# A change to a kernel

A Trainium2 kernel in raw Bass. Each change is traced through the code before it is run; then its result is given, and at the end why.

## The inputs

From the reference program:

~~~python
kernel_name = 'mk_recurrent_d1_jaxref_r8_2b962f'
~~~

The reference program's inputs, by name, type and shape:

~~~text
L0_attn_x: float32 [16, 256, 128]
L0_attn_wq: float32 [32, 4, 4]
L0_attn_wk: float32 [32, 4, 4]
L0_attn_wv: float32 [32, 4, 4]
L0_attn_wi: float32 [4, 384]
L0_attn_bi: float32 [4]
L0_attn_wf: float32 [4, 384]
L0_attn_bf: float32 [4]
L0_attn_ln_w: float32 [128]
L0_ffn_router_w: float32 [128, 8]
L0_ffn_router_b: float32 [8]
L0_ffn_w1: float32 [8, 128, 1024]
L0_ffn_b1: float32 [8, 1024]
L0_ffn_w2: float32 [8, 512, 128]
L0_ffn_b2: float32 [8, 128]
~~~

## The kernel

This version passes the check below. Parts that the changes do not touch are left out, as marked.

~~~python
from contextlib import ExitStack
import concourse.bass as bass
from concourse import mybir
F32 = mybir.dt.float32
F32R = mybir.dt.float32r
BF16 = mybir.dt.bfloat16
I32 = mybir.dt.int32
ALU = mybir.AluOpType
ACT = mybir.ActivationFunctionType
AX = mybir.AxisListType
P = 128
def mlstm_moe_block(nc, x, wq, wk, wv, wi, bi, wf, bf, ln_w, router_w, router_b, w1, b1, w2, b2, out):
    B, S, D = x.shape
    NTOK = B * S
    T = NTOK // P
    NH = bi.shape[0]
    DH = D // NH
    DA = DH + 1
    E = w1.shape[0]
    H2 = w1.shape[2]
    HID = H2 // 2
    HC = HID // P
    R = B * NH
    NBLK = T + E - 1
    WB = H2 + H2 // P
    NX = 4
    CH = 3
    DW = D + 1
    assert NBLK % CH == 0 and S == 2 * P and D == P and R == 64
    NCH = NBLK // CH
    XG = 4
    TG = T // XG
    LG = 2
    TL = T // LG
    DVE_Q = (5, 7)
    GROUPS = [(0, 4), (4, 4), (8, 4), (12, 4)]
    NPC = 8
    TP = T // NPC
    POOL_PIECES = (1, 3, 5)
    WARM = 16
    GT = 8
    EPS_LN = 1e-5
    EPS_N = 1e-8
    NL = E + 2 * NH
    BIG = 3.0e38
    xs_dram = nc.dram_tensor("xs_sorted", (NBLK * P, DW), F32).ap()
    y_dram = nc.dram_tensor("y_tokens", (NTOK, D), F32).ap()
# ... lines 48 to 51 left out
    with ctx:
        def sb(name, shape, dt=F32):
            return ctx.enter_context(nc.sbuf_tensor(name, shape, dt))
        def sem(name):
            return ctx.enter_context(nc.semaphore(name))
        x_sb = sb("x_sb", [P, T, D])
        xw = sb("xw", [P, T, DW])
        xn = xw[:, :, 0:D]
        yg = xn
        xnT = sb("xnT", [P, NTOK])
        u_all = sb("u_all", [P, T, NH, DA])
# ... lines 63 to 69 left out
        ident = sb("ident", [P, P])
        tril = sb("tril", [P, P], BF16)
        ones_bf = sb("ones_bf", [P, P], BF16)
# ... lines 73 to 88 left out
        rw_sb = sb("rw_sb", [P, NL])
        rb_sb = sb("rb_sb", [P, NL])
        gamma = sb("gamma", [P, D])
# ... lines 92 to 95 left out
        NR = 64
# ... lines 97 to 106 left out
        oh = sb("oh", [P, E, T], BF16)
# ... lines 108 to 138 left out
        va = sb("va", [P, 2, 2, NH, DA])
        vw = sb("vw", [P, 2, NH, DA])
        dm = sb("dm", [P, 2, 2, NH, P])
        cm = sb("cm", [P, 2, 2, NH, P])
        st = sb("st", [P, 2, NH, DA])
        ot = sb("ot", [P, NH, DA])
        sq = cm[:, 1, :, :, :].rearrange("p k h s -> p (k h s)").rearrange("p (t h d) -> p t h d", t=GT, h=NH)
        ssum = sb("ssum", [P, GT * NH])
        den = sb("den", [P, GT * NH])
        rden = sb("rden", [P, GT * NH])
        coef = sb("coef", [P, GT * NH])
        xsT = sb("xsT", [P, 2, P])
        sg = dm[:, 0, :, :, :]
        uT = dm[:, 1, :, :, :]
        b_f = dm[0:1, :, :, :, :].rearrange("p a k h s -> p (a k h s)")[:, 0:E * D]
        b_r = cm[0:1, :, :, :, :].rearrange("p a k h s -> p (a k h s)")[:, 0:E * D]
        bank = [ctx.enter_context(nc.psum_tensor(f"bank{i}", [P, 512], F32)) for i in range(8)]
        s_x = [sem(f"s_x{i}") for i in range(XG)]
        s_small = sem("s_small")
        s_const = sem("s_const")
        s_bp = sem("s_bp")
        s_xna = sem("s_xna")
        s_rs = sem("s_rs")
        s_ig = sem("s_ig")
# ... lines 163 to 168 left out
        s_wT = sem("s_wT")
        s_gw = sem("s_gw")
        s_xn = sem("s_xn")
        s_xT = sem("s_xT")
        s_xTe = sem("s_xTe")
        s_xTd = sem("s_xTd")
# ... lines 175 to 177 left out
        s_oh = sem("s_oh")
        s_cnt = sem("s_cnt")
# ... lines 180 to 183 left out
        s_prep = sem("s_prep")
# ... lines 185 to 218 left out
        s_yg = [sem(f"s_yg{i}") for i in range(NPC)]
        s_norm = sem("s_norm")
        s_sy = sem("s_sy")
        s_id = sem("s_id")
        s_fin = sem("s_fin")
        s_finp = sem("s_finp")
        s_prod = sem("s_prod")
        s_out = sem("s_out")
        NSMALL = 12
        block = ctx.enter_context(nc.Block())
        @block.sync
        def _(sp):
            for i in range(XG):
# ... lines 232 to 238 left out
            sp.dma_start(xs_dram.rearrange("(n p) d -> p n d", p=P),
                         pad_row[:, :].unsqueeze(1).to_broadcast([P, NBLK, DW])).then_inc(s_fill, 16)
            sp.wait_ge(s_scat, 16 * T)
            for c in range(NCH):
# ... lines 243 to 247 left out
            for i in range(NX):
                sp.wait_ge(s_yst[i], 16 * CH * len(range(i, NCH, NX)))
            for g in range(NPC):
                ts = slice(g * TP, (g + 1) * TP)
                sp.dma_start(yg[:, ts, :], y_t[:, ts, :]).then_inc(s_yg[g], 16)
            for g in range(NPC):
                ts = slice(g * TP, (g + 1) * TP)
                if g in POOL_PIECES:
                    sp.wait_ge(s_finp, POOL_PIECES.index(g) + 1)
                else:
                    sp.wait_ge(s_fin, len([i for i in range(g + 1) if i not in POOL_PIECES]))
                sp.dma_start(out_t[:, ts, :], yg[:, ts, :]).then_inc(s_out, 16)
            sp.wait_ge(s_out, 16 * NPC)
        @block.gpsimd
        def _(pool):
# ... lines 263 to 265 left out
            pool.iota(xw[:, :, D:DW].bitcast(I32), [[P, T], [0, 1]], base=0, channel_multiplier=1).then_inc(s_id, 1)
            pool.memset(ident[:, :], 0.0).then_inc(s_const, 1)
            pool.memset(block4[:, :], 1.0).then_inc(s_const, 1)
            pool.memset(head_mask[:, :, :], 1.0).then_inc(s_const, 1)
            pool.memset(pick_f[:, :], 0.0).then_inc(s_const, 1)
            pool.memset(tril[:, :], 1.0).then_inc(s_const, 1)
            pool.wait_ge(s_const, 5)
            pool.affine_select(out=ident[:, :], in_=ident[:, :], compare_op=ALU.not_equal, fill=1.0,
# ... lines 274 to 291 left out
            pool.iota(desc8[:, :], [[-1, E]], base=E, channel_multiplier=0,
                      allow_small_or_imprecise_dtypes=True).then_inc(s_const, 1)
            pool.iota(blk_start[:, :], [[P, NBLK]], base=0, channel_multiplier=0,
                      allow_small_or_imprecise_dtypes=True).then_inc(s_const, 1)
            pool.wait_ge(s_const, 16)
            pool.wait_ge(s_small, 16 * NSMALL)
            for n in range(3):
                pool.tensor_tensor(natbd[:, n, :].rearrange("p (g i) -> p g i", i=4),
                                   block4[:, :].rearrange("p (g i) -> p g i", i=4),
                                   nat[:, n, :].unsqueeze(1).to_broadcast([P, P // 4, 4]), ALU.mult).then_inc(s_nat, 1)
            pool.tensor_tensor(gates_w[:, :], gates_raw[:, 0:D], gates_raw[:, D:2 * D], ALU.add).then_inc(s_nat, 1)
            pool.wait_ge(s_nat, 4)
            pool.tensor_tensor(gates_raw[:, 0:D], gates_w[:, :], gates_raw[:, 2 * D:3 * D], ALU.add).then_inc(s_nat, 1)
            pool.tensor_copy(pick[:, :], pick_f[:, :]).then_inc(s_prep, 1)
            pool.tensor_scalar(gamma[:, :], gamma[:, :], 1.0, None, ALU.add).then_inc(s_prep, 1)
            pool.memset(va[:, :, :, :, DH:DA], 1.0).then_inc(s_ones, 1)
            pool.memset(qm[:, :, :, :], 0.0).then_inc(s_ones, 1)
            pool.wait_ge(s_small, 16 * NSMALL)
# ... lines 310 to 323 left out
            def batch_masks(b):
                pool.wait_ge(s_ve, b + 1)
                pool.wait_ge(s_tm, 1)
                if b >= 2:
                    pool.wait_ge(s_stp, b - 1)
                pool.tensor_tensor(vw[:, b % 2, :, :], va[:, b % 2, 0, :, :],
                                   tm[:, 3, NH * b:NH * (b + 1)].unsqueeze(2).to_broadcast([P, NH, DA]),
                                   ALU.mult).then_inc(s_vw, 1)
                for k in range(2):
                    pool.wait_ge(s_dm, 2 * b + k + 1)
                    d = dm[:, b % 2, k, :, :]
                    pool.affine_select(out=d, in_=d, compare_op=ALU.is_ge, fill=0.0, base=0,
                                       pattern=[[0, NH], [1, P]], channel_multiplier=-1).then_inc(s_dsel, 1)
            for b in range(B):
                batch_masks(b)
                if b == 1:
                    pool.wait_ge(s_fill, 16)
                    pool.wait_ge(s_pos, 1)
                if b >= 1:
                    for t in range(3 * (b - 1), min(3 * b, T)):
                        pool.indirect_dma_start(xs_dram, bass.IndirectOffsetOnAxis(ap=pos[:, t:t + 1], axis=0),
                                                xw[:, t, :], None).then_inc(s_scat, 16)
            for j in range(NBLK):
                pool.wait_ge(s_ye, j + 1)
                pool.indirect_dma_start(y_dram, bass.IndirectOffsetOnAxis(
                    ap=xs_sb[:, j // CH % NX, j % CH, D:DW].bitcast(I32), axis=0),
                    ys_sb[:, j // CH % 2, j % CH, :], None, bounds_check=NTOK - 1, oob_is_err=False).then_inc(s_yst[j // CH % NX], 16)
            for g in POOL_PIECES:
                y = yg[:, g * TP:(g + 1) * TP, :]
                pool.wait_ge(s_prod, g + 1)
                pool.tensor_tensor(y, y, x_sb[:, g * TP:(g + 1) * TP, :], ALU.add).then_inc(s_finp, 1)
        @block.scalar
        def _(act):
            for n, w in enumerate((wq, wk, wv)):
                act.dma_start(nat[:, n, :], w.rearrange("h o i -> (h o) i")).then_inc(s_small, 16)
            act.dma_start(rw_sb[:, 0:E], router_w).then_inc(s_small, 16)
            act.dma_start(gates_raw[0:NH, :], wf).then_inc(s_small, 16)
            act.dma_start(gates_raw[NH:2 * NH, :], wi).then_inc(s_small, 16)
            for n, v in ((0, router_b), (E, bf), (E + NH, bi)):
                act.dma_start(rb_sb[:, n:n + v.shape[0]], v.partition_broadcast(P)).then_inc(s_small, 16)
            act.dma_start(gamma[:, :], ln_w.partition_broadcast(P)).then_inc(s_small, 16)
            act.dma_start(b1_nat[:, :], b1.rearrange("e (c p) -> (e c) p", p=P)).then_inc(s_small, 16)
            act.dma_start(b_f, b2.rearrange("e d -> (e d)").unsqueeze(0)).then_inc(s_small, 16)
            act.wait_ge(s_zero, 1)
            act.activation(w_row[:, :], zeros[0:R, 0:P], ACT.Exp).then_inc(s_abs, 1)
            act.wait_ge(s_abs, 1)
            for g in range(LG):
                act.wait_ge(s_rs, g + 1)
                for t in range(g * TL + 1, (g + 1) * TL, 2):
                    act.activation(xn[:, t, :], x_sb[:, t, :], ACT.Identity, scale=rstd[:, t:t + 1],
                                   bias=nmr[:, t:t + 1]).then_inc(s_xna, 1)
                    if t % 4 == 3 and t // 4 >= 1 and t // 4 - 1 not in DVE_Q:
                        q = t // 4 - 1
                        act.wait_ge(s_xT, q + 1)
                        act.activation(xnT[:, q * 512:(q + 1) * 512], bank[q % 2][:, :], ACT.Copy).then_inc(s_xTe, 1)
            act.wait_ge(s_gp, 1)
            act.activation(ga[:, :], bank[6][0:R, 0:S], ACT.Abs).then_inc(s_abs, 1)
            act.wait_ge(s_abs, 2)
            act.activation(gb[:, :], ga[:, :], ACT.Exp, scale=-1.0).then_inc(s_u, 1)
            act.activation(ig[:, :], bank[6][R:2 * R, 0:S], ACT.Copy).then_inc(s_ig, 1)
            act.wait_ge(s_w, 1)
            act.activation(lf[:, :], gc[:, :], ACT.Ln).then_inc(s_ln, 1)
            def evac_qk(b):
                act.wait_ge(s_qkp, b + 1)
                if b >= 2:
                    act.wait_ge(s_o, b - 1)
                for h in range(NH):
                    hs = slice(h * DH, (h + 1) * DH)
                    act.activation(qm[hs, b % 2, h, :], bank[0][hs, 0:S], ACT.Copy)
                act.activation(q1[:, b % 2, :], bank[0][:, P:S], ACT.Copy).then_inc(s_qke, 1)
            def decay(b):
                act.wait_ge(s_mb, b + 1)
                act.wait_ge(s_tm, 1)
                if b >= 2:
                    act.wait_ge(s_cm, 2 * (b - 1))
                for k in range(2):
                    for h in range(NH):
                        src = bank[2 + h // 2][:, (h % 2) * S + k * P:(h % 2) * S + (k + 1) * P]
                        last = act.activation(dm[:, b % 2, k, h, :], src, ACT.Exp,
                                              bias=tm[:, k, NH * b + h:NH * b + h + 1])
                    last.then_inc(s_dm, 1)
            def attention():
                evac_qk(0)
                act.wait_ge(s_mm, 1)
                act.activation(w_row[:, :], gg[:, 0:P], ACT.Exp, bias=nm[:, P - 1:P]).then_inc(s_rows, 1)
                act.activation(eo_row[:, :], mm[:, P:S], ACT.Exp, scale=-1.0, bias=mm[:, P - 1:P]).then_inc(s_rows, 1)
                act.activation(fl_row[:, :], ga[:, :], ACT.Exp, scale=-1.0).then_inc(s_rows, 1)
                decay(0)
                for b in range(B):
                    if b + 1 < B:
                        evac_qk(b + 1)
                        decay(b + 1)
# ... lines 416 to 418 left out
            def copy_w(j):
                e = act.value_load(bexp_i[0:1, j:j + 1], min_val=0, max_val=E - 1)
                if j >= 2:
                    act.wait_ge(s_uu, j - 1)
                act.activation(wc[:, j % 2, HID:WB], w1_sb[:, bass.ds(e, 1), HID:WB], ACT.Copy).then_inc(s_wc, 1)
            act.wait_ge(s_w1, 16 * E)
            act.wait_ge(s_rs, LG)
            act.wait_ge(s_bexp, 1)
            copy_w(0)
            for j in range(NBLK + 1):
                if j < NBLK:
# ... lines 430 to 433 left out
                    for c in range(HC):
                        last = act.activation(sg[:, j % 2, c, :], bank[2 * (j % 2) + 1][:, c * P:(c + 1) * P], ACT.Sigmoid,
                                              bias=wc[:, j % 2, H2 + HC + c:H2 + HC + c + 1])
                    last.then_inc(s_th, 1)
                    if j + 1 < NBLK:
                        copy_w(j + 1)
# ... lines 440 to 445 left out
        def _(dve):
            chain = [0]
            def link(ins, fill=None):
                chain[0] += 1
                ins.then_inc(s_chain, 1)
                if fill:
                    nxt = next(fill, None)
                    if nxt is not None:
                        chain[0] += 1
                        nxt.then_inc(s_chain, 1)
                dve.wait_ge(s_chain, chain[0])
            def rsqrt_steps(v, n):
                a, b, y, y2 = ra[:, 0:n], rb_[:, 0:n], ry[:, 0:n], ry2[:, 0:n]
                yield dve.tensor_scalar(a.bitcast(I32), v.bitcast(I32), 1, None, ALU.logical_shift_right)
                yield dve.tensor_scalar(y.bitcast(I32), a.bitcast(I32), -1.0, float(0x5F3759DF), ALU.mult, ALU.add)
                for _ in range(3):
                    yield dve.tensor_tensor(a, y, y, ALU.mult)
                    yield dve.scalar_tensor_tensor(b, a, -0.5, v, ALU.mult, ALU.mult)
                    yield dve.scalar_tensor_tensor(y2, b, 1.5, y, ALU.add, ALU.mult)
                    y, y2 = y2, y
                return y
            def tile_stats(g):
                for t in range(g * TL, (g + 1) * TL):
                    if t % TG == 0:
                        dve.wait_ge(s_x[t // TG], 16)
                    yield dve.bn_stats(stats[:, t, :], x_sb[:, t, :])
            def weights():
                dve.wait_ge(s_wT, 1)
                dve.wait_ge(s_prep, 2)
                yield dve.tensor_scalar(wqk[:, :], bank[4][:, 0:P], float(DH) ** -0.5, None, ALU.mult)
                yield dve.tensor_copy(wbd[:, :], bank[4][:, P:2 * P])
                yield dve.tensor_copy(rw_sb[:, E:NL], bank[4][:, 2 * P:2 * P + 2 * NH])
                yield dve.tensor_reduce(vmean[:, :], wbd[:, :].rearrange("p (h d) -> p h d", h=NH), AX.X, ALU.add)
                yield dve.tensor_scalar(vmean[:, :], vmean[:, :], -1.0 / DH, None, ALU.mult)
                yield dve.tensor_tensor(wvc[:, :].rearrange("p (h d) -> p h d", h=NH),
                                        wbd[:, :].rearrange("p (h d) -> p h d", h=NH),
                                        vmean[:, :].unsqueeze(2).to_broadcast([P, NH, DH]), ALU.add)
                yield dve.tensor_copy(w1_sb[:, :, H2:WB], bank[5][:, 0:E * (WB - H2)].rearrange("p (e c) -> p e c", e=E))
# ... lines 484 to 486 left out
            for g in range(LG):
# ... lines 488 to 493 left out
                y = ry2[:, 0:TL]
                for ins in rsqrt_steps(veps[:, 0:TL], TL):
                    link(ins, fill)
                link(dve.tensor_copy(rstd[:, gs], y), fill)
                dve.scalar_tensor_tensor(nmr[:, gs], mv[:, gs, 0], -1.0, rstd[:, gs], ALU.mult, ALU.mult).then_inc(s_rs, 1)
                dve.wait_ge(s_rs, g + 1)
                for t in range(g * TL, (g + 1) * TL, 2):
                    dve.tensor_scalar(xn[:, t, :], x_sb[:, t, :], rstd[:, t:t + 1], nmr[:, t:t + 1],
                                      ALU.mult, ALU.add).then_inc(s_xn, 1)
                for ins in fill:
                    link(ins)
            for q in DVE_Q:
                dve.wait_ge(s_xT, q + 1)
                dve.tensor_copy(xnT[:, q * 512:(q + 1) * 512], bank[q % 2][:, :]).then_inc(s_xTd, 1)
            dve.wait_ge(s_lg, 1)
            for k in range(2):
                dve.tensor_tensor(gtok[:, k, :, :, :].rearrange("p y b h -> p b y h"),
                                  bank[2][:, :].rearrange("p (b k c) -> p k b c", k=2, c=NL)[:, k, :, E:NL]
                                  .rearrange("p b (y h) -> p b y h", h=NH),
                                  rb_sb[:, E:NL].rearrange("p (y h) -> p y h", h=NH).unsqueeze(1).to_broadcast([P, B, 2, NH]),
                                  ALU.add).then_inc(s_gt, 1)
            def route():
                yield dve.tensor_tensor(lg[:, :, :], bank[2][:, :].rearrange("p (t c) -> p t c", c=NL)[:, :, 0:E],
                                        rb_sb[:, 0:E].unsqueeze(1).to_broadcast([P, T, E]), ALU.add)
                yield dve.tensor_reduce(rmax[:, :], lg[:, :, :], AX.X, ALU.max)
                yield dve.tensor_tensor(r1[:, :, :], lg[:, :, :], rmax[:, :].unsqueeze(2).to_broadcast([P, T, E]), ALU.is_equal)
                yield dve.tensor_tensor(lg[:, :, :], r1[:, :, :], desc8[:, :].unsqueeze(1).to_broadcast([P, T, E]), ALU.mult)
                yield dve.tensor_reduce(rmax[:, :], lg[:, :, :], AX.X, ALU.max)
# ... lines 522 to 529 left out
            dve.tensor_tensor(oh[:, :, :].rearrange("p e t -> p t e"), rmax[:, :].unsqueeze(2).to_broadcast([P, T, E]),
                              desc8[:, :].unsqueeze(1).to_broadcast([P, T, E]), ALU.is_equal).then_inc(s_oh, 1)
            dve.wait_ge(s_ln, 1)
            dve.wait_ge(s_w, 1)
# ... lines 534 to 537 left out
            def counts():
                dve.wait_ge(s_cnt, 1)
                yield dve.tensor_copy(cnt[:, :, :], bank[3][:, 0:E * T].rearrange("p (e t) -> p e t", e=E))
                yield dve.tensor_copy(pos3[:, :, :], bank[3][:, E * T:2 * E * T].rearrange("p (e t) -> p e t", e=E))
# ... lines 542 to 554 left out
            def routing(part):
                flat = "p e t -> p (e t)"
                if part == 0:
                    link(dve.tensor_tensor_scan(csum[:, :, :].rearrange(flat), cnt[:, :, :].rearrange(flat),
                                                zeros[:, 0:E * T], 0.0, ALU.add, ALU.add))
                    link(dve.tensor_reduce(ecount[:, :], cnt[:, :, :], AX.X, ALU.add))
                if part == 1:
                    link(dve.tensor_scalar(ecount_i[:, :], ecount[:, :], float(P - 1), None, ALU.add))
                    link(dve.tensor_scalar(epad_i[:, :], ecount_i[:, :], 7, 7, ALU.logical_shift_right, ALU.logical_shift_left))
                    link(dve.tensor_copy(epad[:, :], epad_i[:, :]))
                    link(dve.tensor_tensor_scan(eend[:, :], epad[:, :], zeros[:, 0:E], 0.0, ALU.add, ALU.add))
                    link(dve.tensor_tensor(edelta[:, :], eend[:, :], epad[:, :], ALU.subtract))
                    link(dve.tensor_tensor(edelta[:, :], edelta[:, :], csum[:, :, T - 1], ALU.subtract))
                    link(dve.tensor_tensor(edelta[:, :], edelta[:, :], ecount[:, :], ALU.add))
                    link(dve.tensor_tensor(csum[:, :, :], csum[:, :, :], cnt[:, :, :], ALU.subtract))
                    link(dve.tensor_tensor(csum[:, :, :], csum[:, :, :], edelta[:, :].unsqueeze(2).to_broadcast([P, E, T]), ALU.add))
                    link(dve.tensor_tensor(pos3[:, :, :], pos3[:, :, :], csum[:, :, :], ALU.add))
                    link(dve.tensor_tensor(pos3[:, :, :], pos3[:, :, :], oh[:, :, :], ALU.mult))
                    link(dve.tensor_reduce(posf[:, :], pos3[:, :, :].rearrange("p e t -> p t e"), AX.X, ALU.add))
                    dve.tensor_copy(pos[:, :], posf[:, :]).then_inc(s_pos, 1)
                if part == 2:
                    link(dve.tensor_tensor(bcmp[:, :, :], blk_start[:, :].unsqueeze(2).to_broadcast([P, NBLK, E]),
                                           eend[:, :].unsqueeze(1).to_broadcast([P, NBLK, E]), ALU.is_ge))
                    link(dve.tensor_reduce(bexp[:, :], bcmp[:, :, :], AX.X, ALU.add))
                    link(dve.tensor_scalar(bexp[:, :], bexp[:, :], float(E - 1), None, ALU.min))
                    dve.tensor_copy(bexp_i[:, :], bexp[:, :]).then_inc(s_bexp, 1)
            def evac_v(b):
                dve.wait_ge(s_vp, b + 1)
                if b >= 2:
                    dve.wait_ge(s_o, b - 1)
                    dve.wait_ge(s_vw, b - 1)
                dve.tensor_copy(va[:, b % 2, :, :, 0:DH],
                                bank[1][:, 0:2 * P].rearrange("p (k h d) -> p k h d", k=2, d=DH)).then_inc(s_ve, 1)
            def scores(b):
                for k in range(2):
                    dve.wait_ge(s_sc, 2 * b + k + 1)
                    dve.wait_ge(s_dsel, 2 * b + k + 1)
                    if b >= 2:
                        dve.wait_ge(s_o, b - 1)
                    dve.tensor_tensor(cm[:, b % 2, k, :, :], dm[:, b % 2, k, :, :],
                                      bank[4 + k][:, :].rearrange("p (h s) -> p h s", h=NH), ALU.mult).then_inc(s_cm, 1)
            def state(b):
                dve.wait_ge(s_stp, b + 1)
                if b >= 2:
                    dve.wait_ge(s_o, b - 1)
                dve.tensor_tensor(st[:, b % 2, :, :], head_mask[:, :, :],
                                  bank[6][:, 0:NH * DA].rearrange("p (h d) -> p h d", h=NH), ALU.mult).then_inc(s_st, 1)
            def outputs(b):
                dve.wait_ge(s_o, b + 1)
                hd = "p (h d) -> p h d"
                n = NH * DA
                dve.tensor_copy(u_all[:, 2 * b, :, :], bank[7][:, 0:n].rearrange(hd, h=NH))
                link(dve.tensor_tensor(ot[:, :, :], bank[7][:, 2 * n:3 * n].rearrange(hd, h=NH),
                                       tm[:, 2, NH * b:NH * (b + 1)].unsqueeze(2).to_broadcast([P, NH, DA]), ALU.mult))
                dve.tensor_tensor(u_all[:, 2 * b + 1, :, :], ot[:, :, :], bank[7][:, n:2 * n].rearrange(hd, h=NH),
                                  ALU.add).then_inc(s_oe, 1)
            def attention():
                evac_v(0)
                for b in range(B):
                    state(b)
                    scores(b)
                    if b + 1 < B:
                        evac_v(b + 1)
                    outputs(b)
                    if b in (0, 1, 2):
                        routing(b)
            def normalise(g):
                b0, nb = GROUPS[g]
                nt = 2 * nb
                n = nt * NH
                uv = u_all[:, 2 * b0:2 * b0 + nt, :, 0:DH]
                rs = u_all[:, 2 * b0:2 * b0 + nt, :, DH]
                dve.wait_ge(s_oe, b0 + nb)
                yield dve.tensor_tensor(sq[:, 0:nt, :, :], uv, uv, ALU.mult)
                yield dve.tensor_reduce(ssum[:, 0:n], sq[:, 0:nt, :, :], AX.X, ALU.add)
                d4 = den[:, 0:n].rearrange("p (b k h) -> p b k h", k=2, h=NH)
                yield dve.scalar_tensor_tensor(den[:, 0:n].rearrange("p (t h) -> p t h", h=NH), rs, -1.0, rs, ALU.mult, ALU.max)
                yield dve.tensor_tensor(d4, d4, tm[:, 4:6, b0 * NH:(b0 + nb) * NH].rearrange("p k (b h) -> p b k h", h=NH), ALU.max)
                yield dve.tensor_scalar(den[:, 0:n], den[:, 0:n], EPS_N, None, ALU.add)
                yield dve.reciprocal(rden[:, 0:n], den[:, 0:n])
                yield dve.scalar_tensor_tensor(ssum[:, 0:n], ssum[:, 0:n], 1.0 / DH, rden[:, 0:n], ALU.mult, ALU.mult)
                yield dve.tensor_tensor(ssum[:, 0:n], ssum[:, 0:n], rden[:, 0:n], ALU.mult)
                yield dve.tensor_scalar(veps[:, 0:n], ssum[:, 0:n], EPS_LN, None, ALU.add)
                y = yield from rsqrt_steps(veps[:, 0:n], n)
                yield dve.tensor_tensor(coef[:, 0:n], y, rden[:, 0:n], ALU.mult)
                yield dve.tensor_tensor(sq[:, 0:nt, :, :], uv,
                                        coef[:, 0:n].rearrange("p (t h) -> p t h", h=NH).unsqueeze(3).to_broadcast([P, nt, NH, DH]), ALU.mult)
                yield dve.tensor_tensor(uv, sq[:, 0:nt, :, :],
                                        gamma[:, :].rearrange("p (h d) -> p h d", h=NH).unsqueeze(1).to_broadcast([P, nt, NH, DH]), ALU.mult)
            def normalise_all(groups):
                for g in groups:
                    yield from normalise(g)
            def step(steps, count=1):
                for _ in range(count):
                    dve.wait_ge(s_norm, norms[0])
                    ins = next(steps, None)
                    if ins is None:
                        return False
                    norms[0] += 1
                    ins.then_inc(s_norm, 1)
                return True
            norms = [0]
            def finish():
                for g in range(NPC):
                    ts = slice(g * TP, (g + 1) * TP)
                    y = yg[:, ts, :]
                    hd = "p t (h d) -> p t h d"
                    dve.wait_ge(s_yg[g], 16)
                    dve.tensor_tensor(y.rearrange(hd, h=NH), y.rearrange(hd, h=NH), u_all[:, ts, :, 0:DH],
                                      ALU.mult).then_inc(s_prod, 1)
                    if g not in POOL_PIECES:
                        dve.wait_ge(s_prod, g + 1)
                        dve.tensor_tensor(y, y, x_sb[:, ts, :], ALU.add).then_inc(s_fin, 1)
            attention()
            def evac_xs(j):
                dve.wait_ge(s_xsp, j + 1)
                if j >= 2:
                    dve.wait_ge(s_h, j - 1)
                dve.tensor_copy(xsT[:, j % 2, :], bank[4][:, 0:P]).then_inc(s_xse, 1)
            def product(j):
                dve.wait_ge(s_th, j + 1)
                dve.wait_ge(s_h, j + 1)
                if j >= 2:
                    dve.wait_ge(s_yp, j - 1)
                for c in range(HC):
                    last = dve.scalar_tensor_tensor(uT[:, j % 2, c, :], bank[2 * (j % 2)][:, c * P:(c + 1) * P],
                                                    wc[:, j % 2, H2 + c:H2 + c + 1], sg[:, j % 2, c, :], ALU.add, ALU.mult)
                last.then_inc(s_uu, 1)
            def evac_y(j):
                dve.wait_ge(s_sy, j + 1)
                c = j // CH - 2
                if c >= 0 and j % CH == 0:
                    dve.wait_ge(s_yst[c % NX], 16 * CH * (c // NX + 1))
                dve.tensor_tensor(ys_sb[:, (j // CH) % 2, j % CH, :], sy[:, j % 2, :], bank[6 + j % 2][:, 0:D], ALU.mult).then_inc(s_ye, 1)
            def copy_w(j):
                e = dve.value_load(bexp_i[0:1, j:j + 1], min_val=0, max_val=E - 1)
                if j >= 2:
                    dve.wait_ge(s_h, j - 1)
                dve.tensor_copy(wc[:, j % 2, 0:HID], w1_sb[:, bass.ds(e, 1), 0:HID]).then_inc(s_wv, 1)
# ... lines 694 to 713 left out
        def _(pe):
            def evacuated(q):
                if q in DVE_Q:
                    pe.wait_ge(s_xTd, DVE_Q.index(q) + 1)
                else:
                    pe.wait_ge(s_xTe, len([i for i in range(q + 1) if i not in DVE_Q]))
            def transposes(q):
                pe.wait_ge(s_xn, 2 * (q + 1))
                pe.wait_ge(s_xna, 2 * (q + 1))
                if q >= 2:
                    evacuated(q - 2)
                for i in range(4):
                    last = pe.transpose(bank[q % 2][:, i * P:(i + 1) * P], xn[:, 4 * q + i, :], ident[:, :])
                last.then_inc(s_xT, 1)
            def logits(q):
                evacuated(q)
                for t in range(4 * q, 4 * q + 4):
                    last = pe.matmul(bank[2][:, t * NL:(t + 1) * NL], xnT[:, t * P:(t + 1) * P], rw_sb[:, :],
                                     start=True, stop=True)
                if q == T // 4 - 1:
                    last.then_inc(s_lg, 1)
            pe.wait_ge(s_zero, 1)
            pe.wait_ge(s_x[XG - 1], 16)
# ... lines 737 to 741 left out
            pe.matmul(bank[4][:, 0:P], natbd[:, 0, :], natbd[:, 1, :], start=True, stop=True)
            pe.transpose(bank[4][:, P:2 * P], natbd[:, 2, :], ident[:, :])
            pe.transpose(bank[4][:, 2 * P:2 * P + 2 * NH], gates_raw[:, 0:D], ident[0:2 * NH, 0:2 * NH])
            pe.transpose(bank[5][:, 0:E * (WB - H2)], b1_nat[:, :], ident[0:E * (WB - H2), 0:E * (WB - H2)]).then_inc(s_wT, 1)
            for q in range(T // 4):
                transposes(q)
                if q >= T // 8:
                    if q == T // 8:
                        pe.wait_ge(s_rs, LG)
                    logits(q - T // 8)
            for q in range(T // 8, T // 4):
                logits(q)
            for k in range(2):
                pe.wait_ge(s_gt, k + 1)
                last = pe.transpose(bank[6][:, k * P:(k + 1) * P], gtok[:, k, :, :, :].rearrange("p y b h -> p (y b h)"), ident[:, :])
            last.then_inc(s_gp, 1)
            pe.wait_ge(s_oh, 1)
            ohf = oh[:, :, :].rearrange("p e t -> p (e t)")
            pe.matmul(bank[3][:, 0:E * T], ones_bf[:, :], ohf, start=True, stop=True)
            pe.matmul(bank[3][:, E * T:2 * E * T], tril[:, :], ohf, start=True, stop=True).then_inc(s_cnt, 1)
            def project(b):
                xb = xnT[:, b * S:(b + 1) * S]
                if b >= 1:
                    pe.wait_ge(s_qke, b)
                pe.matmul(bank[0][:, 0:S], wqk[:, :], xb, start=True, stop=True).then_inc(s_qkp, 1)
                if b >= 1:
                    pe.wait_ge(s_ve, b)
                for k in range(2):
                    last = pe.matmul(bank[1][:, k * P:(k + 1) * P], xnT[:, b * S + k * P:b * S + (k + 1) * P], wvc[:, :],
                                     start=True, stop=True)
                last.then_inc(s_vp, 1)
            def broadcast(b):
                if b >= 1:
                    pe.wait_ge(s_dm, 2 * b)
                for h in range(NH):
                    r = NH * b + h
                    last = pe.matmul(bank[2 + h // 2][:, (h % 2) * S:(h % 2 + 1) * S],
                                     pick[:, r:r + 1].to_broadcast([P, P]), nm2[:, :], start=True, stop=True)
                last.then_inc(s_mb, 1)
            def scores(b):
                pe.wait_ge(s_qke, b + 1)
                if b >= 1:
                    pe.wait_ge(s_cm, 2 * b)
                for k in range(2):
                    pe.matmul(bank[4 + k][:, :], xnT[:, b * S + k * P:b * S + (k + 1) * P],
                              qm[:, b % 2, :, k * P:(k + 1) * P], start=True, stop=True).then_inc(s_sc, 1)
            def attention():
                project(0)
                scores(0)
                pe.wait_ge(s_mm, 1)
                broadcast(0)
                pe.wait_ge(s_rows, 3)
                idr = ident[0:R, 0:R]
                for n, v in enumerate((gg[:, 0:P], gg[:, P:S], eo_row[:, :], w_row[:, :], fl_row[:, 0:P], fl_row[:, P:S])):
                    last = pe.transpose(bank[7][:, n * R:(n + 1) * R], v, idr)
                last.then_inc(s_tmp, 1)
                pe.wait_ge(s_tm, 1)
                for b in range(B):
                    if b >= 1:
                        scores(b)
                    pe.wait_ge(s_vw, b + 1)
                    if b >= 1:
                        pe.wait_ge(s_st, b)
                    pe.matmul(bank[6][:, 0:NH * DA], xn[:, 2 * b, :],
                              vw[:, b % 2, :, :].rearrange("p h d -> p (h d)"), start=True, stop=True).then_inc(s_stp, 1)
                    if b + 1 < B:
                        project(b + 1)
                        broadcast(b + 1)
                    if b >= 1:
                        pe.wait_ge(s_oe, b)
                    n = NH * DA
                    for k in range(2):
                        pe.wait_ge(s_cm, 2 * b + k + 1)
                        for h in range(NH):
                            pe.matmul(bank[7][:, k * n + h * DA:k * n + (h + 1) * DA], cm[:, b % 2, k, h, :],
                                      va[:, b % 2, k, h, :], start=True, stop=True)
                    pe.wait_ge(s_st, b + 1)
                    pe.matmul(bank[7][:, 2 * n:3 * n], q1[:, b % 2, :],
                              st[:, b % 2, :, :].rearrange("p h d -> p (h d)"), start=True, stop=True).then_inc(s_o, 1)
            pe.wait_ge(s_ones, 2)
            attention()
            def rowsT(j):
                if j % CH == 0:
                    pe.wait_ge(s_xs[j // CH % NX], 16 * (j // CH // NX + 1))
                if j >= 1:
                    pe.wait_ge(s_xse, j)
                pe.transpose(bank[4][:, 0:P], xs_sb[:, j // CH % NX, j % CH, 0:D], ident[:, :]).then_inc(s_xsp, 1)
            def hidden(j):
                pe.wait_ge(s_xse, j + 1)
# ... lines 831 to 833 left out
                for k, done in ((1, s_hg), (0, s_h)):
                    if k == 0:
                        pe.wait_ge(s_wv, j + 1)
                    for c in range(HC):
                        m = (k * HC + c) * P
                        last = pe.matmul(bank[2 * (j % 2) + k][:, c * P:(c + 1) * P], wc[:, j % 2, m:m + P],
                                         xsT[:, j % 2, :], start=True, stop=True)
                    last.then_inc(done, 1)
            def down(j, e):
                pe.wait_ge(s_uu, j + 1)
                if j >= 2:
                    pe.wait_ge(s_ye, j - 1)
                yb = bank[6 + j % 2][:, 0:D]
                pe.matmul(yb, ones_bf[0:65, :], b_parts[0:65, bass.ds(e * D, D)], start=True, stop=False)
                for c in range(HC):
                    last = pe.matmul(yb, uT[:, j % 2, c, :], w2_sb[:, bass.ds(e * (HC * D) + c * D, D)],
                                     start=False, stop=(c == HC - 1))
                last.then_inc(s_yp, 1)
            pe.wait_ge(s_w2, 16)
            pe.wait_ge(s_bp, 7)
# ... lines 854 to 862 left out
_INS = ["L0_attn_x", "L0_attn_wq", "L0_attn_wk", "L0_attn_wv", "L0_attn_wi", "L0_attn_bi", "L0_attn_wf", "L0_attn_bf",
        "L0_attn_ln_w", "L0_ffn_router_w", "L0_ffn_router_b", "L0_ffn_w1", "L0_ffn_b1", "L0_ffn_w2", "L0_ffn_b2"]
def kernel(**inputs):
# ... lines 866 to 871 left out
    for name in _INS:
        a = _np.ascontiguousarray(inputs[name])
        arrays[f"in_{name}"] = a
        args.append(nc.dram_tensor(f"in_{name}", a.shape, _mybir.dt.from_np(a.dtype), kind="ExternalInput").ap())
    shape = tuple(inputs["L0_attn_x"].shape)
    out = nc.dram_tensor("out_x", shape, _mybir.dt.float32, kind="ExternalOutput").ap()
# ... lines 878 to 881 left out
~~~

## The check

Each version is built for the chip and then run in the instruction-level simulator with its race detector on. The run must end, and the outputs must be finite and agree with the reference within bounds. A version can fail by a data race, a semaphore race, a deadlock, NaN or inf, wrong values, a read of memory that it has not written, or a refusal by the build. The simulator fills memory that was never written with NaN and refuses most reads of bytes that still belong to an earlier tile. The race detector takes semaphore waits and drains, with what follows from them, as order. Queue order serves between TensorE's matmuls and transposes, except in the row-tile case below; on another engine it does not order a compute instruction's write after an earlier compute instruction's read, whatever the distance. It also counts as data races, when nothing orders them, two engines on one PSUM bank and 32-partition quadrant, reads included; two matmuls from different row tiles of one tiling mode into one bank and quadrant; and two Pool instructions in which different Q7 cores both read or both write the same 16 partitions, the cores being counted from each operand's start partition. A wait on an engine's compute instruction covers its earlier compute instructions. Most reads of SBUF or PSUM bytes last written under another tensor's name are refused, padding included.

## Change 1, to the kernel above

~~~diff
--- before.py
+++ after.py
@@ -38,6 +38,8 @@
     TP = T // NPC
     POOL_PIECES = (1, 3, 5)
     WARM = 16
+    NSTEPS = 26
+    GAMMA_AT = (9, 18, 27, 36)
     GT = 8
     EPS_LN = 1e-5
     EPS_N = 1e-8
@@ -142,7 +144,8 @@
         cm = sb("cm", [P, 2, 2, NH, P])
         st = sb("st", [P, 2, NH, DA])
         ot = sb("ot", [P, NH, DA])
-        sq = cm[:, 1, :, :, :].rearrange("p k h s -> p (k h s)").rearrange("p (t h d) -> p t h d", t=GT, h=NH)
+        sqs = [cm[:, i, :, :, :].rearrange("p k h s -> p (k h s)").rearrange("p (t h d) -> p t h d", t=GT, h=NH)
+               for i in range(2)]
         ssum = sb("ssum", [P, GT * NH])
         den = sb("den", [P, GT * NH])
         rden = sb("rden", [P, GT * NH])
@@ -153,6 +156,7 @@
         b_f = dm[0:1, :, :, :, :].rearrange("p a k h s -> p (a k h s)")[:, 0:E * D]
         b_r = cm[0:1, :, :, :, :].rearrange("p a k h s -> p (a k h s)")[:, 0:E * D]
         bank = [ctx.enter_context(nc.psum_tensor(f"bank{i}", [P, 512], F32)) for i in range(8)]
+        xT_bank = [bank[i] for i in (0, 1, 3, 7)]
         s_x = [sem(f"s_x{i}") for i in range(XG)]
         s_small = sem("s_small")
         s_const = sem("s_const")
@@ -222,6 +226,7 @@
         s_id = sem("s_id")
         s_fin = sem("s_fin")
         s_finp = sem("s_finp")
+        s_gam = sem("s_gam")
         s_prod = sem("s_prod")
         s_out = sem("s_out")
         NSMALL = 12
@@ -336,11 +341,11 @@
                                        pattern=[[0, NH], [1, P]], channel_multiplier=-1).then_inc(s_dsel, 1)
             for b in range(B):
                 batch_masks(b)
-                if b == 1:
+                if b == 3:
                     pool.wait_ge(s_fill, 16)
                     pool.wait_ge(s_pos, 1)
-                if b >= 1:
-                    for t in range(3 * (b - 1), min(3 * b, T)):
+                if b >= 3:
+                    for t in range(3 * (b - 3), min(3 * (b - 2), T)):
                         pool.indirect_dma_start(xs_dram, bass.IndirectOffsetOnAxis(ap=pos[:, t:t + 1], axis=0),
                                                 xw[:, t, :], None).then_inc(s_scat, 16)
             for j in range(NBLK):
@@ -348,6 +353,13 @@
                 pool.indirect_dma_start(y_dram, bass.IndirectOffsetOnAxis(
                     ap=xs_sb[:, j // CH % NX, j % CH, D:DW].bitcast(I32), axis=0),
                     ys_sb[:, j // CH % 2, j % CH, :], None, bounds_check=NTOK - 1, oob_is_err=False).then_inc(s_yst[j // CH % NX], 16)
+                if j in GAMMA_AT:
+                    g = GAMMA_AT.index(j)
+                    b0, nb = GROUPS[g]
+                    pool.wait_ge(s_norm, NSTEPS * (g + 1))
+                    pool.tensor_tensor(u_all[:, 2 * b0:2 * (b0 + nb), :, 0:DH], sqs[g % 2],
+                                       gamma[:, :].rearrange("p (h d) -> p h d", h=NH).unsqueeze(1).to_broadcast([P, GT, NH, DH]),
+                                       ALU.mult).then_inc(s_gam, 1)
             for g in POOL_PIECES:
                 y = yg[:, g * TP:(g + 1) * TP, :]
                 pool.wait_ge(s_prod, g + 1)
@@ -375,7 +387,7 @@
                     if t % 4 == 3 and t // 4 >= 1 and t // 4 - 1 not in DVE_Q:
                         q = t // 4 - 1
                         act.wait_ge(s_xT, q + 1)
-                        act.activation(xnT[:, q * 512:(q + 1) * 512], bank[q % 2][:, :], ACT.Copy).then_inc(s_xTe, 1)
+                        act.activation(xnT[:, q * 512:(q + 1) * 512], xT_bank[q % 4][:, :], ACT.Copy).then_inc(s_xTe, 1)
             act.wait_ge(s_gp, 1)
             act.activation(ga[:, :], bank[6][0:R, 0:S], ACT.Abs).then_inc(s_abs, 1)
             act.wait_ge(s_abs, 2)
@@ -470,11 +482,8 @@
                         dve.wait_ge(s_x[t // TG], 16)
                     yield dve.bn_stats(stats[:, t, :], x_sb[:, t, :])
             def weights():
-                dve.wait_ge(s_wT, 1)
-                dve.wait_ge(s_prep, 2)
                 yield dve.tensor_scalar(wqk[:, :], bank[4][:, 0:P], float(DH) ** -0.5, None, ALU.mult)
                 yield dve.tensor_copy(wbd[:, :], bank[4][:, P:2 * P])
-                yield dve.tensor_copy(rw_sb[:, E:NL], bank[4][:, 2 * P:2 * P + 2 * NH])
                 yield dve.tensor_reduce(vmean[:, :], wbd[:, :].rearrange("p (h d) -> p h d", h=NH), AX.X, ALU.add)
                 yield dve.tensor_scalar(vmean[:, :], vmean[:, :], -1.0 / DH, None, ALU.mult)
                 yield dve.tensor_tensor(wvc[:, :].rearrange("p (h d) -> p h d", h=NH),
@@ -497,6 +506,9 @@
                 link(dve.tensor_copy(rstd[:, gs], y), fill)
                 dve.scalar_tensor_tensor(nmr[:, gs], mv[:, gs, 0], -1.0, rstd[:, gs], ALU.mult, ALU.mult).then_inc(s_rs, 1)
                 dve.wait_ge(s_rs, g + 1)
+                if g == 0:
+                    dve.wait_ge(s_wT, 1)
+                    dve.tensor_copy(rw_sb[:, E:NL], bank[4][:, 2 * P:2 * P + 2 * NH]).then_inc(s_gw, 1)
                 for t in range(g * TL, (g + 1) * TL, 2):
                     dve.tensor_scalar(xn[:, t, :], x_sb[:, t, :], rstd[:, t:t + 1], nmr[:, t:t + 1],
                                       ALU.mult, ALU.add).then_inc(s_xn, 1)
@@ -504,7 +516,7 @@
                     link(ins)
             for q in DVE_Q:
                 dve.wait_ge(s_xT, q + 1)
-                dve.tensor_copy(xnT[:, q * 512:(q + 1) * 512], bank[q % 2][:, :]).then_inc(s_xTd, 1)
+                dve.tensor_copy(xnT[:, q * 512:(q + 1) * 512], xT_bank[q % 4][:, :]).then_inc(s_xTd, 1)
             dve.wait_ge(s_lg, 1)
             for k in range(2):
                 dve.tensor_tensor(gtok[:, k, :, :, :].rearrange("p y b h -> p b y h"),
@@ -512,6 +524,7 @@
                                   .rearrange("p b (y h) -> p b y h", h=NH),
                                   rb_sb[:, E:NL].rearrange("p (y h) -> p y h", h=NH).unsqueeze(1).to_broadcast([P, B, 2, NH]),
                                   ALU.add).then_inc(s_gt, 1)
+            dve.wait_ge(s_prep, 2)
             def route():
                 yield dve.tensor_tensor(lg[:, :, :], bank[2][:, :].rearrange("p (t c) -> p t c", c=NL)[:, :, 0:E],
                                         rb_sb[:, 0:E].unsqueeze(1).to_broadcast([P, T, E]), ALU.add)
@@ -566,13 +579,14 @@
                     link(dve.tensor_tensor(edelta[:, :], eend[:, :], epad[:, :], ALU.subtract))
                     link(dve.tensor_tensor(edelta[:, :], edelta[:, :], csum[:, :, T - 1], ALU.subtract))
                     link(dve.tensor_tensor(edelta[:, :], edelta[:, :], ecount[:, :], ALU.add))
+                if part == 2:
                     link(dve.tensor_tensor(csum[:, :, :], csum[:, :, :], cnt[:, :, :], ALU.subtract))
                     link(dve.tensor_tensor(csum[:, :, :], csum[:, :, :], edelta[:, :].unsqueeze(2).to_broadcast([P, E, T]), ALU.add))
                     link(dve.tensor_tensor(pos3[:, :, :], pos3[:, :, :], csum[:, :, :], ALU.add))
                     link(dve.tensor_tensor(pos3[:, :, :], pos3[:, :, :], oh[:, :, :], ALU.mult))
                     link(dve.tensor_reduce(posf[:, :], pos3[:, :, :].rearrange("p e t -> p t e"), AX.X, ALU.add))
                     dve.tensor_copy(pos[:, :], posf[:, :]).then_inc(s_pos, 1)
-                if part == 2:
+                if part == 3:
                     link(dve.tensor_tensor(bcmp[:, :, :], blk_start[:, :].unsqueeze(2).to_broadcast([P, NBLK, E]),
                                            eend[:, :].unsqueeze(1).to_broadcast([P, NBLK, E]), ALU.is_ge))
                     link(dve.tensor_reduce(bexp[:, :], bcmp[:, :, :], AX.X, ALU.add))
@@ -616,7 +630,7 @@
                     if b + 1 < B:
                         evac_v(b + 1)
                     outputs(b)
-                    if b in (0, 1, 2):
+                    if b < 4:
                         routing(b)
             def normalise(g):
                 b0, nb = GROUPS[g]
@@ -625,8 +639,14 @@
                 uv = u_all[:, 2 * b0:2 * b0 + nt, :, 0:DH]
                 rs = u_all[:, 2 * b0:2 * b0 + nt, :, DH]
                 dve.wait_ge(s_oe, b0 + nb)
-                yield dve.tensor_tensor(sq[:, 0:nt, :, :], uv, uv, ALU.mult)
-                yield dve.tensor_reduce(ssum[:, 0:n], sq[:, 0:nt, :, :], AX.X, ALU.add)
+                sq = sqs[g % 2]
+                halves = [(i * nt // 2, (i + 1) * nt // 2) for i in range(2)]
+                if g >= 2:
+                    dve.wait_ge(s_gam, g - 1)
+                for a, b in halves:
+                    yield dve.tensor_tensor(sq[:, a:b, :, :], uv[:, a:b, :, :], uv[:, a:b, :, :], ALU.mult)
+                for a, b in halves:
+                    yield dve.tensor_reduce(ssum[:, a * NH:b * NH], sq[:, a:b, :, :], AX.X, ALU.add)
                 d4 = den[:, 0:n].rearrange("p (b k h) -> p b k h", k=2, h=NH)
                 yield dve.scalar_tensor_tensor(den[:, 0:n].rearrange("p (t h) -> p t h", h=NH), rs, -1.0, rs, ALU.mult, ALU.max)
                 yield dve.tensor_tensor(d4, d4, tm[:, 4:6, b0 * NH:(b0 + nb) * NH].rearrange("p k (b h) -> p b k h", h=NH), ALU.max)
@@ -637,10 +657,10 @@
                 yield dve.tensor_scalar(veps[:, 0:n], ssum[:, 0:n], EPS_LN, None, ALU.add)
                 y = yield from rsqrt_steps(veps[:, 0:n], n)
                 yield dve.tensor_tensor(coef[:, 0:n], y, rden[:, 0:n], ALU.mult)
-                yield dve.tensor_tensor(sq[:, 0:nt, :, :], uv,
-                                        coef[:, 0:n].rearrange("p (t h) -> p t h", h=NH).unsqueeze(3).to_broadcast([P, nt, NH, DH]), ALU.mult)
-                yield dve.tensor_tensor(uv, sq[:, 0:nt, :, :],
-                                        gamma[:, :].rearrange("p (h d) -> p h d", h=NH).unsqueeze(1).to_broadcast([P, nt, NH, DH]), ALU.mult)
+                for a, b in halves:
+                    yield dve.tensor_tensor(sq[:, a:b, :, :], uv[:, a:b, :, :],
+                                            coef[:, a * NH:b * NH].rearrange("p (t h) -> p t h", h=NH).unsqueeze(3).to_broadcast([P, b - a, NH, DH]),
+                                            ALU.mult)
             def normalise_all(groups):
                 for g in groups:
                     yield from normalise(g)
@@ -660,6 +680,7 @@
                     y = yg[:, ts, :]
                     hd = "p t (h d) -> p t h d"
                     dve.wait_ge(s_yg[g], 16)
+                    dve.wait_ge(s_gam, len(GROUPS))
                     dve.tensor_tensor(y.rearrange(hd, h=NH), y.rearrange(hd, h=NH), u_all[:, ts, :, 0:DH],
                                       ALU.mult).then_inc(s_prod, 1)
                     if g not in POOL_PIECES:
@@ -720,10 +741,10 @@
             def transposes(q):
                 pe.wait_ge(s_xn, 2 * (q + 1))
                 pe.wait_ge(s_xna, 2 * (q + 1))
-                if q >= 2:
-                    evacuated(q - 2)
+                if q >= 4:
+                    evacuated(q - 4)
                 for i in range(4):
-                    last = pe.transpose(bank[q % 2][:, i * P:(i + 1) * P], xn[:, 4 * q + i, :], ident[:, :])
+                    last = pe.transpose(xT_bank[q % 4][:, i * P:(i + 1) * P], xn[:, 4 * q + i, :], ident[:, :])
                 last.then_inc(s_xT, 1)
             def logits(q):
                 evacuated(q)
@@ -745,20 +766,14 @@
             pe.transpose(bank[5][:, 0:E * (WB - H2)], b1_nat[:, :], ident[0:E * (WB - H2), 0:E * (WB - H2)]).then_inc(s_wT, 1)
             for q in range(T // 4):
                 transposes(q)
-                if q >= T // 8:
-                    if q == T // 8:
-                        pe.wait_ge(s_rs, LG)
-                    logits(q - T // 8)
-            for q in range(T // 8, T // 4):
-                logits(q)
+                if q >= 1:
+                    pe.wait_ge(s_gw, 1)
+                    logits(q - 1)
+            logits(T // 4 - 1)
             for k in range(2):
                 pe.wait_ge(s_gt, k + 1)
                 last = pe.transpose(bank[6][:, k * P:(k + 1) * P], gtok[:, k, :, :, :].rearrange("p y b h -> p (y b h)"), ident[:, :])
             last.then_inc(s_gp, 1)
-            pe.wait_ge(s_oh, 1)
-            ohf = oh[:, :, :].rearrange("p e t -> p (e t)")
-            pe.matmul(bank[3][:, 0:E * T], ones_bf[:, :], ohf, start=True, stop=True)
-            pe.matmul(bank[3][:, E * T:2 * E * T], tril[:, :], ohf, start=True, stop=True).then_inc(s_cnt, 1)
             def project(b):
                 xb = xnT[:, b * S:(b + 1) * S]
                 if b >= 1:
@@ -786,7 +801,6 @@
                     pe.matmul(bank[4 + k][:, :], xnT[:, b * S + k * P:b * S + (k + 1) * P],
                               qm[:, b % 2, :, k * P:(k + 1) * P], start=True, stop=True).then_inc(s_sc, 1)
             def attention():
-                project(0)
                 scores(0)
                 pe.wait_ge(s_mm, 1)
                 broadcast(0)
@@ -818,6 +832,11 @@
                     pe.wait_ge(s_st, b + 1)
                     pe.matmul(bank[7][:, 2 * n:3 * n], q1[:, b % 2, :],
                               st[:, b % 2, :, :].rearrange("p h d -> p (h d)"), start=True, stop=True).then_inc(s_o, 1)
+            project(0)
+            pe.wait_ge(s_oh, 1)
+            ohf = oh[:, :, :].rearrange("p e t -> p (e t)")
+            pe.matmul(bank[3][:, 0:E * T], ones_bf[:, :], ohf, start=True, stop=True)
+            pe.matmul(bank[3][:, E * T:2 * E * T], tril[:, :], ohf, start=True, stop=True).then_inc(s_cnt, 1)
             pe.wait_ge(s_ones, 2)
             attention()
             def rowsT(j):
~~~

### Trace

1. Hunks in order.
- Adds `NSTEPS = 26` and `GAMMA_AT`. `sq` becomes `sqs`, two views over `cm[:, 0]` and `cm[:, 1]`.
- `xT_bank` = banks 0, 1, 3, 7. Adds `s_gam`.
- Pool: token scatters start at b = 3. A gamma multiply on Pool, behind `s_norm`, runs at j = 9, 18, 27, 36.
- ACT and DVE evacuations read `xT_bank[q % 4]`.
- `weights()` loses its `s_wT` and `s_prep` waits and the `rw_sb` copy. The copy moves to g == 0 and increments `s_gw`. `s_prep` is waited for after the gtok ops.
- Routing is split into four parts.
- `normalise` uses halves and drops the gamma step. `finish` waits `s_gam` 4.
- PE: transposes use four banks, logits run one quarter behind, and `project(0)` and the counting matmuls move.

2. Sizes: `GROUPS` gives B = 16, S = 256, T = 32. R = 64 gives NH = 4, DH = 32. The routing constants fit E = 8, NBLK = 39, NCH = 13.

3. Do the four transpose banks get reused too early? q = 0..3 use banks 0, 1, 3, 7. q = 4 waits `evacuated(0)`, s_xTe 1; q = 6 waits `evacuated(2)`, s_xTe 3; q = 7 waits `evacuated(3)`, s_xTe 4. The final `logits(7)` waits s_xTd 2, and `logits(6)` waits s_xTe 6, which matches ACT's quarters 0, 1, 2, 3, 4, 6. Banks 0, 1, 3 and 7 are thus empty before `project(0)`, the counts and the later bank 7 work.

4. Can the logits lag lock up? `logits(0)` follows `transposes(1)`, which needs s_xna 4. ACT reaches that at t = 7 and then evacuates q = 0 on s_xT 1. In the middle, `logits(5)` comes after `transposes(6)` and needs s_xTd 1; DVE gives it on s_xT 6, already posted. At the end DVE evacuates q = 7 on s_xT 8, posted before `logits(7)`. No cycle.

5. `rw_sb`: the copy waits s_wT 1, and PE waits s_gw 1 before any logits. The definition of `fill` is left out. With weights as the fill of g = 1, or drained at the end of g = 0, its reads of banks 4 and 5 follow the same s_wT wait. PE waits s_gt before `project(0)`, covering DVE's earlier `wqk` and `wvc` writes. Any hidden use of `s_gw` cannot be judged.

6. `project(0)` now precedes `pe.wait_ge(s_ones, 2)`. ACT's `evac_qk(0)` waits only s_qkp 1 and writes `qm`, which Pool zeroes with `pool.memset(qm...).then_inc(s_ones, 1)`. Formerly s_qkp implied s_ones. Is the write still ordered? `s_prep` comes from Pool instructions before the memset, so it does not cover it. ACT's earlier `act.wait_ge(s_w, 1)` would cover it if Pool issues the s_w increment after the memset, but the s_w producer is left out. This is a possible data race, undecided by the printed lines.

7. Routing: part 2 runs after `outputs(2)` and posts s_pos. Pool waits for it at b = 3 after `batch_masks(3)`. Those masks need s_ve 4 and s_dm 8; DVE's `evac_v(3)` precedes `outputs(2)`, and ACT's `decay(3)` needs s_cm 4, posted in `scores(1)`. No cycle. Scatters for b = 3..13 cover 3·10 = 30 up to 32 tiles, all T. Part 3 posts s_bexp at b = 3.

8. `sqs[0]` overlays `cm[:, 0]`. Its last attention readers are PE matmuls of batch 14. The first normalise step runs on DVE after `attention()`, whose `outputs(15)` waits s_o 16, so the reads are over. `b_r` is an older view of the same tensor `cm`.

9. Gamma multiply on Pool: all operands are in SBUF, which Pool may use. Group 0 has b0 = 0, nb = 4, so `u_all[:, 0:8, :, 0:DH]` matches `sqs[0]` of 8 × 4 × 32. The buffer is reused at g = 2 behind s_gam 1 and at g = 3 behind s_gam 2.

10. How many s_norm increments does one group produce? `step` does `ins.then_inc(s_norm, 1)` once per yield.
- squares, two halves: 2
- reductions, two halves: 2, total 4
- `den` negate-and-max, max with `tm`, add EPS_N, reciprocal, first `ssum` product, second `ssum` product, `veps`: 7, total 11
- `rsqrt_steps`: shift, multiply-add, then 3 × 3: 11, total 22
- `coef`: 1, total 23
- scaling, two halves: 2, total 25

11. The constant says 26. Is a yield missed in the gap between the two normalise hunks? The first ends at new line 652 and the next starts at 657. The four lines between are EPS_N, reciprocal and the two `ssum` products, all counted. The old generator had 1 + 1 + 7 + 11 + 1 + 1 + 1 = 23. Three halves add 3 and the removed gamma step takes 1, giving 25. The value 26 fits a count that kept the removed step.

12. Pool trips of `pool.wait_ge(s_norm, NSTEPS * (g + 1))`:
- g = 0 at j = 9: 26, met by the first step of group 1 (25 + 1).
- g = 1 at j = 18: 52, met by group 2's second step (50 + 2). Group 2 first needs s_gam 1, already available from the g = 0 multiply.
- g = 2 at j = 27: 78, met by group 3's third step. Group 3 first needs s_gam 2, posted at j = 18.
- g = 3 at j = 36: 104. All four groups together yield 4 × 25 = 100. When `next(steps, None)` returns None, `step` returns False with no increment.

13. Could another increment fill the missing 4? The DVE loop that calls `step` is left out. Every printed increment of s_norm is in `step`, paired with `norms[0]`, and the diff adds none. On the printed lines the semaphore stops at 100.

14. Consequence: Pool blocks after its scatter for j = 36. Scatters 37 and 38 never issue, so chunk 12 (12 % 4 = 0) never completes `s_yst[0]`. SP waits for 16·3·4 = 192 there and receives 160. No y_t load starts, s_yg stays 0, and `finish` on DVE never proceeds. It would also need s_gam 4, which stays at 3. These waits hold on every schedule.

15. Weighing: the unreachable wait for 104 against 100 follows from printed lines and holds on every schedule. The `qm` write is a possible race, earlier in time, but depends on lines left out of the print. The forecast is a hang with Pool waiting at j = 36.

Verdict before the run: it deadlocks (chance of passing: 4 in 100).

### Result

The version deadlocked.

~~~text
DeadlockException: Deadlock detected!
simulate(): machine quiescent with 6 timeline(s) still parked — deadlock:
  Core 0: PL is stuck at I-565 (TensorTensor, kernel.py:360): s_norm (Sem180) is 100 and must be >= 104. Everything found on this core that adds to it has run; DVE I-3792 (TensorTensor, kernel.py:661) is the last in program order.
  Core 0: PE is stuck at I-6975 (EventSemaphore, just after kernel.py:868): barrier_Pool_Activation_PE_DVE_SP_release (Sem97) is 0 and must be >= 1. PL I-6982 (EventSemaphore) would add 4, but comes 11 instructions after I-565, where PL is stuck.
  Core 0: SP is stuck at I-102 (EventSemaphore, just before kernel.py:257): s_yst0 (Sem168) is 160 and must be >= 192. PL I-569 (DMACopy, kernel.py:353) would add 16, but comes 2 instructions after I-565, where PL is stuck; 1 more instruction would add to it.
  Core 0: DVE is stuck at I-3966 (EventSemaphore, just before kernel.py:684): s_yg0 (Sem172) is 0 and must be >= 16. SP I-104 (DMACopy, kernel.py:257) would add 16, but comes 2 instructions after I-102, where SP is stuck.
  Core 0: ACT is stuck at I-6973 (EventSemaphore, just after kernel.py:456): barrier_Pool_Activation_PE_DVE_SP_release (Sem97) is 0 and must be >= 1. PL I-6982 (EventSemaphore) would add 4, but comes 11 instructions after I-565, where PL is stuck.
~~~

## Trying a fix

Steps 10 to 14 found this fault: the message's 100 is four groups of 25 yields, and its 104 is Pool's wait with `NSTEPS = 26` at the last group. The constant must equal the yields of `normalise`; padding the generator would only serve a wrong number.

~~~diff
--- before.py
+++ after.py
@@ -39,5 +39,5 @@
     POOL_PIECES = (1, 3, 5)
     WARM = 16
-    NSTEPS = 26
+    NSTEPS = 25
     GAMMA_AT = (9, 18, 27, 36)
     GT = 8
~~~

Pool now waits for 25, 50, 75 and 100, each posted by the second scaling half of its group, so `sqs` is complete when the multiply reads it. `s_gam` reaches 4, and the last two scatters release SP and `finish`. The smaller counts create no new cycle. The remaining risk is the `qm` write of step 6, likely ordered by left-out lines, and values that the hang kept from comparison. Chance of passing: 90 in 100.

The patched version passed the check.

The run confirms that waits for 25, 50, 75 and 100 are met, that the program ends and that its values agree with the reference; the patched version was not run on a chip. The patch cures the fault: each wait now ends with its own group's last scaling half. It gives up no part of the change. That left-out lines order the `qm` write, called likely in the forecast, follows from the pass, as far as the checker goes.

## Why change 1 failed

The rule is in the code: a `wait_ge` ends only if enough increments exist. Before the change the gamma multiply was a step on DVE, and `step` waited for `norms[0]`, a count kept as the steps were issued, so no constant had to match. The Trainium skill's debugging page lists unsatisfiable semaphore waits as a cause of hangs, so a chip would hang too.

The trace in hindsight. The forecast of a hang was right, and steps 10, 12 and 14 decided it.

Step 13 rested on the left-out loop that calls `step`; the message settles it, stating that everything found that adds to the semaphore has run.

Step 6 left a possible race on `qm` open. The patched version has the same order of `project(0)` and the `s_ones` wait, so the checker's rules are met there. The lines that order the writes are left out, and the pass settles nothing about a chip. Step 5's doubt over hidden use of `s_gw` and over `fill` is likewise closed only for the checker.

To carry over. When a change makes one engine wait for a constant times a group number, count the increments that one group really yields after the edit, and test the last group, since later groups can hide an excess in all the earlier waits.
